# A change to a kernel

A Trainium2 kernel in raw Bass. Each change is traced through the code before it is run; then its result is given, and at the end why.

## The inputs

From the reference program:

~~~python
kernel_name = 'mk_gnn_resnorm_d2_gnn_r8_f4b518'
~~~

The reference program's inputs, by name, type and shape:

~~~text
x: float32 [6250, 160]
src: int32 [100000]
dst: int32 [100000]
edge_attr_10: float32 [100000, 10]
edge_attr_32: float32 [100000, 32]
edge_attr_4: float32 [100000, 4]
node_vec1: float32 [6250, 1]
L0_gnn_W1: float32 [64, 8, 64]
L0_gnn_W2: float32 [32, 8, 64]
L0_gnn_W3: float32 [64, 8, 32]
L0_gnn_W4: float32 [32, 8, 32]
L0_gnn_Wm: float32 [160, 160]
L0_gnn_bm: float32 [160]
L0_gnn_Wu: float32 [320, 160]
L0_gnn_bu: float32 [160]
L1_gnn_W_si0: float32 [64, 64]
L1_gnn_W_si1: float32 [32, 32]
L1_gnn_W_l1_0: float32 [64, 64]
L1_gnn_W_l1_1: float32 [32, 32]
L1_gnn_W_l2_00: float32 [64, 64]
L1_gnn_W_l2_10: float32 [32, 64]
L1_gnn_W_l2_01: float32 [64, 32]
L1_gnn_W_l2_11: float32 [32, 32]
L1_gnn_W_fc1: float32 [10, 100]
L1_gnn_W_fc2: float32 [100, 192]
~~~

## The kernel

This version passes the check below. Parts that the changes do not touch are left out, as marked.

~~~python
import math
from contextlib import ExitStack
import concourse.bass as bass
from concourse import mybir
F32 = mybir.dt.float32
I32 = mybir.dt.int32
BF16 = mybir.dt.bfloat16
ALU = mybir.AluOpType
ACT = mybir.ActivationFunctionType
AX = mybir.AxisListType
P = 128
NODES, EDGES = 6250, 100000
BLOCKS = 50
NODE_ROWS = BLOCKS * P
TILES = 784
PAD_NODE = NODES
CHUNK = 16
CHUNKS = TILES // CHUNK
WINDOW = 4
SPAN = 40
FAST_BLOCKS = -(-NODES // P)
TPB = 5
BLOCK_EDGES = TPB * P
HALF = BLOCK_EDGES // 2
SUB = 32
SUBS = P // SUB
TAIL = CHUNK * P
SMALL_BLOCKS = SUBS * FAST_BLOCKS
# ... lines 29 to 44 left out
K3 = 1.0 / math.sqrt(S * 8) / math.sqrt(2.0)
K4 = 1.0 / math.sqrt(V * 8) / math.sqrt(2.0)
class Chain:
    def __init__(self, eng, sem, base=0):
        self.eng, self.sem, self.base, self.n = eng, sem, base, 0
    def step(self, ins):
        self.n += 1
        return ins.then_inc(self.sem, 1)
    def settle(self):
        self.eng.wait_ge(self.sem, self.base + self.n)
# ... lines 55 to 61 stand in the diff
        for lead, fn in stages:
# ... lines 63 to 76 stand in the diff
def choose(eng, order, fast, slow):
    odd = eng.value_load(order[0:1, 0:1], min_val=0, max_val=1)
    with eng.If(odd == 0):
        fast(eng)
    with eng.Else():
        slow(eng)
class Shared:
    pass
def build_program(nc, t, out):
    ctx = ExitStack()
    with ctx:
# ... lines 88 to 99 left out
        v.placed = dram("placed", (FAST_BLOCKS * SLOTS, RW))
        v.sums1 = [dram(f"sums1_{r}", (TABLE_ROWS, UW)) for r in range(COPIES)]
        v.y_table = dram("y_table", (FAST_BLOCKS * P, D))
        v.block_start = nc.dram_tensor("block_start", (2 * P, 1), I32).ap()
        v.length_parts = nc.dram_tensor("length_parts", (30, TILES * P + TAIL), BF16).ap()
        v.chunk_group = nc.dram_tensor("chunk_group", (CHUNKS + 1, 1), I32).ap()
        v.tile_slot = nc.dram_tensor("tile_slot", (1, TILES + 4), I32).ap()
        v.split_rows = nc.dram_tensor("split_rows", (2, TILES * P), BF16).ap()
        v.tile_base = dram("tile_base", (CHUNKS, CHUNK))
# ... lines 109 to 134 left out
        v.before = sb("before", [P, P])
        v.earlier = sb("earlier", [P, CHUNK, CHUNK])
        v.held = [sb(f"held{k}", [P, FAST_BLOCKS]) for k in range(2)]
# ... lines 138 to 147 left out
        v.block_base = sb("block_base", [P, SMALL_BLOCKS])
# ... lines 149 to 155 left out
def setup_phase(nc, t, v):
    with ExitStack() as local:
# ... lines 158 to 181 left out
        with nc.Block() as block:
            @block.sync
            def _(sp):
                def load(dst, src):
                    n_loads[0] += 1
                    sp.dma_start(dst, src).then_inc(loaded, 16)
                load(v.w1[:], t["w1"])
                load(v.w3[:], t["w3"])
                load(v.w_node0[:], t["w_node0"])
                load(v.w_node1[:], t["w_node1"])
                for i in range(3):
                    load(v.w2[32 * i:32 * i + 32, :], t["w2"])
                    load(v.w4[32 * i:32 * i + 32, :], t["w4"])
                load(v.wm_t[:, 0, :], t["wm_t"][0:P, :])
                load(v.wm_t[0:32, 1, :], t["wm_t"][P:D, :])
                load(v.wu_bot[:, 0, :], t["wu_bot"][0:P, :])
                load(v.wu_bot[0:32, 1, :], t["wu_bot"][P:D, :])
                load(v.wu_s[:], t["wu_top"][0:S, :])
                load(v.wu_v[:], t["wu_top"][S:D, :])
                load(v.bu[:], t["bu"])
                load(v.w_out0[:], t["w_out0"])
                load(v.w_out1[:], t["w_out1"])
                load(v.fc1[:], t["fc1"])
                load(v.fc2[:], t["fc2"])
                load(v.src_int[:], t["src_cols"])
                load(v.dst_int[:], t["dst_cols"])
                load(v.a_col[:], t["a_cols"])
                sp.dma_start(lengths[:], t["e10_t"].rearrange("r e -> (r e)").rearrange("(p q) -> p q", p=P)).then_inc(lengths_in, 16)
                sp.wait_ge(zeroed, 2)
                for j in range(3):
                    for i in range(3):
                        load(fc1_all[32 * j + 10 * i:32 * j + 10 * i + 10, :], t["fc1"])
                load(v.w_post[0:S, 0:64], t["w_out0"][0:S, :])
                load(v.w_post[S:P, 64:96], t["w_out1"][0:S, :])
                for i in range(3):
                    load(v.w_post[32 * i:32 * i + 32, 96 + 32 * i:128 + 32 * i], t["w_out1"][S:96, :])
                load(v.w_post[96:128, 192:256], t["w_out0"][S:96, :])
                load(v.w_post[0:32, 256:320], t["w_out0"][S:96, :])
                load(v.w_post[32:64, 320:384], t["w_out0"][S:96, :])
                sp.wait_ge(zeroed, 3)
                sp.dma_start(v.placed.rearrange("(a s) d -> a s d", s=SLOTS)[:, LEAST:, :].rearrange("a (p r) d -> p a (r d)", p=P),
                             zeros[:].unsqueeze(1).broadcast_to([P, FAST_BLOCKS, TAIL_ROWS * RW // P])).then_inc(cleared, 16)
# ... lines 224 to 229 left out
            def _(pool):
# ... lines 231 to 234 left out
                pool.iota(v.block_base[:], [[SUB, SMALL_BLOCKS]], base=0, channel_multiplier=0, allow_small_or_imprecise_dtypes=True)
# ... lines 236 to 249 left out
            def _(dve):
# ... lines 251 to 297 left out
            def _(pe):
# ... lines 299 to 304 left out
def products_phase(nc, t, v):
    with ExitStack() as local:
# ... lines 307 to 316 left out
        hot = [v.sb(f"r_hot{k}", [P, FAST_BLOCKS, CHUNK], F32, local) for k in range(2)]
        count = [v.sb(f"r_count{k}", [P, FAST_BLOCKS], F32, local) for k in range(2)]
        ties = [v.sb(f"r_ties{k}", [P, CHUNK, CHUNK], F32, local) for k in range(2)]
        tied = [v.sb(f"r_tied{k}", [P, CHUNK], F32, local) for k in range(2)]
        picked = v.sb("r_picked", [P, CHUNK, FAST_BLOCKS], F32, local)
# ... lines 322 to 328 left out
        with nc.Block() as block:
            @block.gpsimd
            def _(pool):
                for k in range(2):
                    pool.memset(g[k][:], 0.0).then_inc(blank, 1)
                with pool.Fori(0, BLOCKS // 2) as i:
                    for k in range(2):
# ... lines 336 to 342 left out
                        chain.step(pool.tensor_tensor(tied[k][:], ties[k][:, :, 0:1].rearrange("p a b -> p (a b)"), ties[k][:, :, 1:2].rearrange("p a b -> p (a b)"), ALU.add))
            @block.sync
            def _(sp):
                sp.wait_ge(blank, 2)
                sp.sem_inc(g_free, 2)
                def load(i, k):
# ... lines 349 to 352 left out
                def store(i, k):
# ... lines 354 to 357 left out
                def landed(i, k):
                    sp.wait_ge(g_out[k], i * 16 + 16)
                    sp.sem_inc(g_free, 1)
                skewed(sp, BLOCKS, 2, (3, load), (1, store), (0, landed))
            @block.tensor
            def _(pe):
                pe.sem_inc(banks_full, 4)
                with pe.Fori(0, BLOCKS // 2) as i:
                    for k in range(2):
# ... lines 367 to 380 left out
                        pe.matmul(bank[7][:, 256:256 + FAST_BLOCKS], v.before[:], count[k][:], start=True, stop=False)
                        pe.matmul(bank[7][:, 256:256 + FAST_BLOCKS], v.ones[:], v.held[k][:], start=False, stop=True).then_inc(banks_full, 1)
# ... lines 383 to 387 left out
            def _(act):
                act.sem_inc(act_done, 2)
                with act.Fori(0, BLOCKS // 2) as i:
# ... lines 391 to 401 left out
            def _(dve):
                dve.sem_inc(dve_done, 2)
                dve.sem_inc(rank_chain, 8)
                with dve.Fori(0, BLOCKS // 2) as i:
                    for k in range(2):
# ... lines 407 to 411 left out
                        dve.tensor_tensor(hot[k][:], own.unsqueeze(1).broadcast_to([P, FAST_BLOCKS, CHUNK]),
                                          v.count_row[:, 0:FAST_BLOCKS].unsqueeze(2).broadcast_to([P, FAST_BLOCKS, CHUNK]), ALU.is_equal).then_inc(hot_ready, 1)
# ... lines 414 to 423 left out
                        dve.tensor_tensor(picked[:], hot[k][:].rearrange("p a t -> p t a"),
                                          bank[7][:, 256:256 + FAST_BLOCKS].unsqueeze(1).broadcast_to([P, CHUNK, FAST_BLOCKS]), ALU.mult).then_inc(dve_done, 1)
                        dve.wait_ge(dve_done, b * 2 + 4)
                        chain.step(dve.tensor_tensor(v.held[1 - k][:], v.held[k][:], count[k][:], ALU.add))
# ... lines 428 to 431 left out
                        chain.step(dve.scalar_tensor_tensor(v.slot[:, at], v.bucket[:, at], float(SLOTS), place[:], ALU.mult, ALU.add))
def windows_phase(nc, t, v):
    with ExitStack() as local:
        grid = v.sb("grid", [CHUNKS, CHUNK, P], I32, local)
        part_int = v.sb("part_int", [CHUNKS, 2, CHUNK * P], I32, local)
        part = v.sb("part", [CHUNKS, 2, CHUNK * P], BF16, local)
        misfit = v.sb("misfit", [FAST_BLOCKS, 4], F32, local)
        held_summed = v.sem("held_summed", local)
        misfit_ready = v.sem("misfit_ready", local)
        next_first = v.sb("next_first", [CHUNKS, 1], I32, local)
        falls = v.sb("falls", [CHUNKS, CHUNK * P], F32, local)
        fall = v.sb("fall", [CHUNKS, 4], F32, local)
# ... lines 444 to 462 left out
        small = v.sb("small", [CHUNKS, 8, CHUNK], F32, local)
        least, most, base, over, rel = (small[:, n, :] for n in range(5))
        ints = v.sb("ints", [CHUNKS, 3, CHUNK], I32, local)
        chunk = v.sb("chunk", [CHUNKS, 4], F32, local)
        chunk_int = v.sb("chunk_int", [CHUNKS, 2], I32, local)
        zero_int = v.sb("zero_int", [1, 1], I32, local)
        odd = v.sb("odd", [CHUNKS, 1], I32, local)
# ... lines 470 to 480 left out
        with nc.Block() as block:
            @block.sync
            def _(sp):
                sp.dma_start(grid[:], t["dst_rows"].rearrange("(c j) e -> c j e", j=CHUNK)).then_inc(grid_in, 16)
                sp.dma_start(next_first[:], t["dst_flat"][CHUNK * P:CHUNK * P * (CHUNKS + 1), :].rearrange("(c e) a -> c (e a)", c=CHUNKS)[:, 0:1], allow_slow_non_contiguous=True).then_inc(grid_in, 16)
                sp.dma_start(tile_last[:], t["dst_cols"][P - 1:P, :].broadcast_to([P, TILES])).then_inc(lasts_in, 16)
                sp.wait_ge(tables_ready, 1)
                sp.dma_start(v.chunk_group[0:CHUNKS, :], chunk_int[:, 0:1]).then_inc(tables_out, 16)
                sp.dma_start(v.chunk_group[CHUNKS:, :], zero_int[:]).then_inc(tables_out, 16)
# ... lines 490 to 494 left out
                for n in range(2):
                    sp.dma_start(v.split_rows[n, :].rearrange("(c e) -> c e", c=CHUNKS), part[:, n, :]).then_inc(tables_out, 16)
# ... lines 497 to 503 left out
            def _(pool):
# ... lines 505 to 512 left out
            def _(dve):
                chain = Chain(dve, chain_sem)
                chain.step(dve.memset(zero_int[:], 0))
                chain.step(dve.memset(zero_slots[:], 0))
                dve.wait_ge(lasts_in, 16)
                dve.wait_ge(iotas, 3)
                for n in range(4):
                    chain.step(dve.tensor_scalar(junk[:, n, :], tile_last[:], bound[:, n:n + 1], None, ALU.is_lt, ALU.add, accum_out=full_tiles[:, n:n + 1]))
# ... lines 521 to 524 left out
                for n, mask in enumerate((-64, 63)):
                    chain.step(dve.tensor_scalar(part_int[:, n, :], nodes, mask, None, ALU.bitwise_and))
# ... lines 527 to 529 left out
                chain.step(dve.tensor_reduce(least, grid[:], AX.X, ALU.min))
                chain.link(dve.tensor_reduce(most, grid[:], AX.X, ALU.max))
# ... lines 532 to 536 left out
                chain.step(dve.tensor_scalar(chunk_int[:, 0:1], chunk[:, 1:2], 0.25, None, ALU.mult))
                chain.link(dve.tensor_scalar(rel, base, chunk[:, 1:2], 0.25, ALU.subtract, ALU.mult))
                chain.step(dve.tensor_scalar(small[:, 5, :], rel, float(SPAN - WINDOW), 0.0, ALU.subtract, ALU.max))
                chain.link(dve.tensor_tensor(over, most, base, ALU.subtract))
                chain.link(dve.tensor_scalar(small[:, 6, :], over, float(4 * WINDOW - 1), 0.0, ALU.subtract, ALU.max))
                chain.link(dve.tensor_tensor(small[:, 7, :], small[:, 5, :], small[:, 6, :], ALU.add))
                chain.step(dve.tensor_reduce(chunk[:, 2:3], small[:, 7, :], AX.X, ALU.add))
# ... lines 544 to 546 left out
                chain.step(dve.tensor_scalar(chunk[:, 3:4], chunk_int[:, 1:2], float(SPAN), None, ALU.mult))
# ... lines 548 to 554 left out
                chain.step(dve.tensor_tensor(falls[:, 0:CHUNK * P - 1], nodes[:, 0:CHUNK * P - 1], nodes[:, 1:], ALU.is_gt))
                chain.link(dve.tensor_tensor(fall[:, 0:1], nodes[:, CHUNK * P - 1:], next_first[:], ALU.is_gt))
                chain.link(dve.tensor_reduce(fall[:, 1:2], falls[:, 0:CHUNK * P - 1], AX.X, ALU.max))
                chain.step(dve.tensor_tensor(fall[:, 2:3], fall[:, 0:1], fall[:, 1:2], ALU.add))
                dve.wait_ge(nodes_in, 64)
                for n in range(4):
                    chain.step(dve.tensor_scalar(junk[:, n, 0:P], edge_nodes[:, n, :], bound[:, n:n + 1], None, ALU.is_lt, ALU.add, accum_out=inside[:, n:n + 1]))
                chain.step(dve.tensor_scalar(full_tiles[:], full_tiles[:], float(TILES - 1), float(P), ALU.min, ALU.mult))
# ... lines 563 to 568 left out
                chain.step(dve.tensor_scalar(misfit[:, 0:1], violations[0:FAST_BLOCKS, 16:17], float(SLOTS), 0.0, ALU.subtract, ALU.max))
                chain.link(dve.tensor_scalar(misfit[:, 1:2], violations[0:FAST_BLOCKS, 16:17], -1.0, float(LEAST), ALU.mult, ALU.add))
# ... lines 571 to 577 left out
            def _(pe):
                pe.wait_ge(counted, 1)
                pe.matmul(violations[0:FAST_BLOCKS, 16:17], v.held[BLOCKS % 2][:], v.ones[:, 0:1], start=True, stop=True).then_inc(held_summed, 1)
                pe.wait_ge(excess_ready, 1)
                pe.wait_ge(misfit_ready, 1)
                pe.matmul(violations[0:1, 0:1], chunk[:, 2:3], v.ones[0:CHUNKS, 0:1], start=True, stop=False)
                pe.matmul(violations[0:1, 0:1], misfit[:, 3:4], v.ones[0:FAST_BLOCKS, 0:1], start=False, stop=True).then_inc(violations_summed, 1)
                for k in range(2):
                    pe.matmul(violations[0:1, 8:9], excess[:, k:k + 1], v.ones[:, 0:1], start=(k == 0), stop=False)
                pe.matmul(violations[0:1, 8:9], fall[:, 2:3], v.ones[0:CHUNKS, 0:1], start=False, stop=True).then_inc(order_summed, 1)
def normalise(dve, act_wait, chain, raw, stats, outs, signal, passed):
# ... lines 589 to 594 left out
    for out_view, in_view in outs:
        chain.step(dve.tensor_scalar(out_view, in_view, stats[:, 6:7], stats[:, 10:11], ALU.subtract, ALU.mult))
    chain.settle()
def layer0(nc, t, v):
    with ExitStack() as local:
        U = COPIES
        N = 4
# ... lines 602 to 606 left out
        placed_rows = [flat[:, ROWS * RW * k:ROWS * RW * (k + 1)].rearrange("p (j d) -> p j d", d=RW) for k in range(N)]
        tables = [flat[:, COPIES * MW * k:COPIES * MW * (k + 1)].rearrange("p (r d) -> p r d", d=MW) for k in range(N)]
# ... lines 609 to 624 left out
        each = lambda name, shape: [v.sb(f"{name}{k}", shape, F32, local) for k in range(N)]
# ... lines 626 to 657 left out
        loads = [v.sem(f"n_loads{k}", local) for k in range(N)]
        blocks_in = [v.sem(f"n_blocks_in{k}", local) for k in range(N)]
        stores = [v.sem(f"n_stores{k}", local) for k in range(N)]
# ... lines 661 to 677 left out
        with nc.Block() as block:
            def nodes_sync(sp, fast):
                sp.sem_inc(stored, N)
                def load_rows(i, k):
                    b = i * N + k
                    if fast:
# ... lines 684 to 689 left out
                def load(i, k):
                    at = bass.ds((i * N + k) * P, P)
                    sp.wait_ge(raw_chain, (i * N + k) * 3 + 1)
                    sp.dma_start(x[k][:], t["x"][at, :]).then_inc(loads[k], 16)
                    sp.dma_start(xs[k][:], t["x_t"][0:S, at]).then_inc(loads[k], 16)
                    sp.dma_start(xv[k][:], t["x_t"][S:D, at]).then_inc(loads[k], 16)
                def store(i, k):
                    sp.wait_ge(outs_ready, i * N + k + 3)
                    sp.dma_start(v.y_table[bass.ds((i * N + k) * P, P), :], y[k][:]).then_inc(stores[k], 16)
# ... lines 699 to 705 stand in the diff
                    if free is not None:
                        sp.wait_ge(expanded, free)
                    half = (c % 2) * SPAN
                    sp.dma_start(windows[:, bass.ds(half, SPAN), :],
                                 v.products.rearrange("(g n) (b c) -> (n b) g c", n=4, b=NB)[:, bass.ds(group, SPAN), :]).then_inc(chunk_landed, 16)
                def load_batch(i, h):
                    sp.wait_ge(built, i * CHUNK + 4 * h + 4)
                    edges = bass.ds(i * (CHUNK * P) + h * (4 * P), 4 * P)
                    sp.dma_start(id_rows[h][:], v.split_rows[:, edges]).then_inc(edges_in[h], 16)
                    for n in range(4):
                        sp.dma_start(features[h][32 * n:32 * n + 32, :, :].rearrange("p a b -> p (a b)"), t["e32_t"][:, edges]).then_inc(edges_in[h], 16)
                load_chunk(0)
                sp.wait_ge(chunk_landed, 16)
# ... lines 719 to 725 stand in the diff
                    for h in range(2):
                        load_batch(c + 1, h)
                    sp.wait_ge(chunk_landed, c * 16 + 32)
                    sp.sem_inc(chunk_ready, 1)
                for h in range(2, 4):
                    load_batch(CHUNKS - 1, h)
                sp.wait_ge(f_done, TILE_RING + TILES)
                sp.sem_inc(agg_full, N)
                nodes_sync(sp, True)
            def slow_sync(sp):
# ... lines 736 to 739 left out
                with sp.Fori(0, TILES // U) as i:
# ... lines 741 to 746 left out
                sp.sem_inc(sums_full, N)
                nodes_sync(sp, False)
            @block.sync
            def _(sp):
                choose(sp, v.scattered_order, fast_sync, slow_sync)
            def fast_gpsimd(pool):
                pool.sem_inc(f_done, TILE_RING)
                def scatter(i, k):
                    if k % TILE_RING == 0:
                        pool.wait_ge(slots_taken, i * 2 + k // TILE_RING + 1)
                    pool.wait_ge(copied, i * CHUNK + k + 5)
                    pool.sem_inc(passed, 1)
                    pool.indirect_dma_start(v.placed[:, :], bass.IndirectOffsetOnAxis(slots_now[k // TILE_RING][:, k % TILE_RING:k % TILE_RING + 1], 0),
                                            message[:, k % TILE_RING, :], None).then_inc(scattered[k % TILE_RING], 16)
# ... lines 761 to 767 stand in the diff
                def gather(i, k):
                    tile = i * U + k
                    pool.wait_ge(messages, tile + 1)
                    pool.wait_ge(idx_ready, tile + 1)
                    pool.sem_inc(passed, 1)
                    pool.indirect_dma_start(rows[k % 2].rearrange("p b d -> p (b d)"), None, v.products[:, :],
                                            bass.IndirectOffsetOnAxis(source_idx[k][:, 0:1], 0)).then_inc(rows_in[k], 16)
                def scatter(i, k):
                    tile = i * U + k
# ... lines 777 to 782 left out
                with pool.Fori(0, TILES // U) as i:
                    for k in range(U):
                        gather(i, k)
                        if k:
                            scatter(i, k - 1)
                    scatter(i, U - 1)
            @block.gpsimd
            def _(pool):
                choose(pool, v.scattered_order, fast_gpsimd, slow_gpsimd)
            def nodes_vector(dve, fast):
                dve.sem_inc(raw_chain, 3 * N)
                dve.sem_inc(outs_ready, 2)
                def select(i, k):
                    b = i * N + k
                    dve.wait_ge(blocks_in[k], i * 16 + 16)
                    dve.wait_ge(agg_full, b + N - 1)
# ... lines 799 to 803 left out
                def measure(i, k):
                    b = i * N + k
                    chain = Chain(dve, raw_chain, b * 3 + 3 * N)
# ... lines 807 to 812 left out
                def norm(i, k):
                    b = i * N + k
# ... lines 815 to 818 left out
                    chain.step(dve.tensor_scalar(xn_parts[k][:, 0:S], raw[k][:, 0:S], mean, scale, ALU.subtract, ALU.mult))
                    chain.step(dve.tensor_scalar(xn_parts[k][:, S:D].rearrange("p (i c) -> p i c", i=3),
# ... lines 821 to 823 left out
                def finish(i, k):
                    b = i * N + k
                    a = v.a_col[:, bass.ds(b, 1)]
                    dve.wait_ge(outs_full, b + 1)
                    dve.wait_ge(stored, b + 1)
                    out = p_out[k % 2]
                    parts = out[:, 128:320].rearrange("p (i w) -> p i w", i=3)
                    dve.tensor_scalar(y[k][:, 0:S], out[:, 0:S], a, None, ALU.mult)
                    dve.tensor_scalar(y[k][:, S:D].rearrange("p (i c) -> p i c", i=3), parts[:, :, 0:V], a, None, ALU.mult)
                    own = v.own[:, bass.ds(b, 1), :].rearrange("p a d -> p (a d)")
                    dve.scalar_tensor_tensor(own[:, 0:S], out[:, S:128], a, xn_parts[k][:, 0:S], ALU.mult, ALU.add)
# ... lines 835 to 841 stand in the diff
                dve.memset(message[:, :, D:MW], 1.0).then_inc(ones_set, 1)
                dve.sem_inc(built, 16)
                def build(i, k):
                    tile, h, q = i * CHUNK + k, k // 4, k % 4
                    if k % TILE_RING == 0:
                        dve.wait_ge(f_done, tile + 1)
                        dve.tensor_copy(slots_now[k // TILE_RING][:], v.slot[:, bass.ds(tile, TILE_RING)]).then_inc(slots_taken, 1)
                    dve.wait_ge(edges_in[h], i * 80 + 80)
                    dve.wait_ge(ids_spread, i * 4 + h + 1)
                    dve.wait_ge(expanded, tile + 13)
                    for j in range(WINDOW):
# ... lines 853 to 859 stand in the diff
                dve.memset(flat[:, 0:17 * MW], 0.0).then_inc(zeroed, 1)
                dve.memset(msg[:, :, D:MW], 1.0).then_inc(ones_set, 1)
                dve.wait_ge(ones_set, 1)
                dve.sem_inc(messages, 2)
                with dve.Fori(0, TILES // U) as i:
                    for k in range(U):
                        tile = i * U + k
                        chain = Chain(dve, prepared, tile * STEPS)
                        dve.wait_ge(scatter_done, tile + 1)
                        dve.tensor_copy(source_idx[k][:], v.dst_int[:, bass.ds(tile, 1)]).then_inc(idx_ready, 1)
# ... lines 870 to 873 left out
                        chain.step(dve.tensor_tensor(target_idx[k][:], dup[:, k:k + 1], v.src_col[:, bass.ds(tile, 1)], ALU.max))
# ... lines 875 to 881 left out
            def _(dve):
                choose(dve, v.scattered_order, fast_vector, slow_vector)
            def nodes_tensor(pe, fast):
                def sum_rows(i, k):
                    b = i * N + k
# ... lines 887 to 891 left out
                def turn_sums(i, k):
                    b = i * N + k
                    pe.wait_ge(loads[k], i * 48 + 48)
                    if fast:
# ... lines 896 to 907 left out
                    pe.wait_ge(raw_chain, b * 3 + 3 * N - 5)
# ... lines 909 to 911 left out
                def update(i, k):
                    pe.wait_ge(sums_turned, i * N + k + 3)
                    pe.matmul(p_h[k % 2], at_a[k][:], v.wmu_a[:], start=False, stop=False)
                    pe.matmul(p_h[k % 2], at_b[k][:], v.wmu_b[:], start=False, stop=True).then_inc(h_full, 1)
                def turn_xn(i, k):
                    b = i * N + k
# ... lines 918 to 920 left out
                    pe.transpose(p_xn[k % 2][0:S, 0, :], xn_parts[k][:, 0:S], v.ident[:])
                    for c in range(3):
                        last = pe.transpose(p_xn[k % 2][0:V, 1 + c, :], xn_parts[k][:, S + 32 * c:S + 32 * c + 32], v.ident[:])
                    last.then_inc(xn_full, 1)
                def outputs(i, k):
                    b = i * N + k
                    pe.wait_ge(xn_turned, b + 3)
                    pe.wait_ge(outs_ready, b + 1)
                    pe.matmul(p_out[k % 2][:, 0:128], xn_s[k][:], v.w_node0[:], start=True, stop=True)
                    for c in range(3):
# ... lines 931 to 937 stand in the diff
                slots = [0] * CHUNK
                def load_slots(i):
                    _, slots[:] = nc.values_load_multi_w_load_instructions(
                        v.tile_slot[:, bass.ds(i * CHUNK + 4, CHUNK)], engines=(mybir.EngineType.PE,), min_val=0, max_val=2 * SPAN - WINDOW)
                def spread_ids(i, k):
                    if k % 4:
                        return
                    h = k // 4
                    pe.wait_ge(edges_in[h], i * 80 + 80)
                    pe.wait_ge(built, i * CHUNK + 4 * h + 12)
                    pe.matmul(p_node[h % 2].rearrange("p a b -> p (a b)"), v.ones2[:], id_rows[h][:], start=True, stop=True).then_inc(ids_spread, 1)
                slots[CHUNK - 1] = pe.value_load(v.tile_slot[:, 3:4], min_val=0, max_val=2 * SPAN - WINDOW)
                pe.sem_inc(expanded, CHUNK)
                def expand(i, k):
                    tile, q = i * CHUNK + k, k % 4
                    slot = slots[(k - 1) % CHUNK]
                    pe.wait_ge(chunk_ready, i + 1)
                    pe.wait_ge(built, tile + 17)
                    pe.wait_ge(copied, tile + 1)
                    for j in range(WINDOW):
# ... lines 958 to 964 stand in the diff
                pe.sem_inc(sums_ready, U)
                with pe.Fori(0, TILES // U) as i:
                    for k in range(U):
                        tile = i * U + k
                        pe.wait_ge(messages, tile + 3)
                        pe.matmul(summed[k][:, 0:MW], same[:, k, :], msg[:, k, :], start=True, stop=True).then_inc(sums_ready, 1)
                pe.wait_ge(totals, TILES)
                nodes_tensor(pe, False)
            @block.tensor
            def _(pe):
                choose(pe, v.scattered_order, fast_tensor, slow_tensor)
            def nodes_scalar(act, fast):
                act.sem_inc(sums_turned, 2)
                act.sem_inc(xn_turned, 2)
                def copy_agg(i, k):
                    act.wait_ge(agg_full, i * N + k + N + 1)
                    act.copy(agg[k][:], p_agg[k % 2]).then_inc(agg_taken, 1)
                def copy_sums(i, k):
                    act.wait_ge(sums_full, i * N + k + (1 if fast else N + 1))
                    act.copy(at_a[k][:], p_turn[k % 2][:, 0, :])
                    act.copy(at_b[k][:], p_turn[k % 2][0:33, 1, :]).then_inc(sums_turned, 1)
                def root(i, k):
                    act.wait_ge(var_ready, i * N + k + 1)
                    act.activation(stats[k][:, 9:10], stats[k][:, 8:9], ACT.Sqrt).then_inc(rooted, 1)
                def copy_xn(i, k):
                    act.wait_ge(xn_full, i * N + k + 1)
# ... lines 991 to 997 stand in the diff
                act.sem_inc(copied, U)
                act.wait_ge(ones_set, 1)
                def copy_messages(i, k):
                    tile, q = i * CHUNK + k, k % 4
                    if q == 0:
                        act.wait_ge(f_done, tile + 4)
# ... lines 1004 to 1010 stand in the diff
                    for k in range(U):
                        tile = i * U + k
                        act.wait_ge(scatter_done, tile + 1)
                        act.wait_ge(sums_ready, tile + 5)
                        act.copy(total[:, k, :], summed[k][:, 0:MW]).then_inc(totals, 1)
                nodes_scalar(act, False)
            @block.scalar
            def _(act):
                choose(act, v.scattered_order, fast_scalar, slow_scalar)
def layer1_edges(nc, t, v):
    with ExitStack() as local:
# ... lines 1022 to 1039 left out
        sums_t = v.sb("sums_t", [P, 3, 4, SUBS, SUB], F32, local)
# ... lines 1041 to 1088 left out
        BODY = SUBS * TPB
        ALL = SMALL_BLOCKS * TPB
        def block_end(fn):
            def at(i, k):
                if k % TPB == TPB - 1:
                    fn(i, k // TPB, i * SUBS + k // TPB)
            return at
        def group_end(fn):
            def at(i, k):
                if k == BODY - 1:
                    fn(i)
            return at
        with nc.Block() as block:
            def fast_sync(sp):
                sp.sem_inc(hid_full, 4)
                sp.sem_inc(weighed, BODY)
                sp.wait_ge(padded, 2)
                def load_block(i, q):
                    b = i * SUBS + q
                    first = sp.value_load(v.block_start[bass.ds(b, 1), :], min_val=0, max_val=TILES * P)
                    edges = bass.ds(first, BLOCK_EDGES)
                    sp.wait_ge(weighed, b * TPB + TPB)
                    sp.sem_inc(passed_sp, 1)
                    sp.dma_start(b_rec[q][:].rearrange("p j a -> p (j a)"), t["records"][edges, :].rearrange("(p j) a -> p (j a)", p=P)).then_inc(rec_in[q], 16)
                    sp.wait_ge(hid_full, b * 2 + 2)
# ... lines 1114 to 1120 stand in the diff
                    for h in range(TABLE_ROWS // P // 3):
                        sp.dma_start(v.sums1[r].rearrange("(p a) d -> p (a d)", p=P)[:, h * 3 * UW:(h + 1) * 3 * UW],
                                     msg[:, 0:3, :, :].rearrange("p a g c -> p (a g c)")).then_inc(cleared, 16)
                with sp.Fori(0, TILES // U) as i:
                    for k in range(U):
                        tile = i * U + k
                        sp.wait_ge(sums_ready, tile + 1)
                        sp.dma_start(attr[:, k, :], t["e4_cols"][:, bass.ds(tile, 1), :].rearrange("p a b -> p (a b)")).then_inc(edges_in[k], 16)
                        sp.dma_start(lengths[:, k, :], t["e10_t"][:, bass.ds(tile * P, P)]).then_inc(edges_in[k], 16)
                        sp.dma_start(targets[:, k, :], t["dst_rows"][bass.ds(tile, 1), :].broadcast_to([P, P])).then_inc(edges_in[k], 16)
            @block.sync
            def _(sp):
                choose(sp, v.unblocked_order, fast_sync, slow_sync)
            def fast_gpsimd(pool):
                def gather(i, k):
                    q, j = k // TPB, k % TPB
                    if j == 0:
                        pool.wait_ge(rec_in[q], i * 16 + 16)
                    pool.wait_ge(weighed, i * BODY + k + BODY - R + 1)
# ... lines 1140 to 1146 stand in the diff
                def gather(i, k):
                    pool.wait_ge(sums_ready, i * U + k + 1)
                    pool.wait_ge(idx_ready, i * U + k + 1)
                    pool.sem_inc(passed, 1)
                    pool.indirect_dma_start(y[:, k, :], None, v.y_table[:, :],
                                            bass.IndirectOffsetOnAxis(source_idx[k][:, 0:1], 0)).then_inc(y_in[k], 16)
                def scatter(i, k):
                    pool.wait_ge(totals, i * U + k + 1)
                    pool.sem_inc(passed, 1)
                    pool.indirect_dma_start(v.sums1[k][:, :], bass.IndirectOffsetOnAxis(target_idx[k][:, 0:1], 0),
                                            total[:, k, :], None, compute_op=ALU.add).then_inc(scattered[k], 16)
                def landed(i, k):
                    pool.wait_ge(scattered[k], i * 16 + 16)
                    pool.sem_inc(scatter_done, 1)
                skewed(pool, TILES, U, (3, gather), (1, scatter), (0, landed))
            @block.gpsimd
            def _(pool):
                choose(pool, v.unblocked_order, fast_gpsimd, slow_gpsimd)
            def fast_vector(dve):
                for q in range(2):
                    dve.memset(b_lengths[q][:], 0.0).then_inc(padded, 1)
                def localise(i, q):
                    b = i * SUBS + q
                    dve.wait_ge(rec_in[q], i * 16 + 16)
                    dve.tensor_scalar(b_column[q][:], b_rec[q][:, :, 1], v.block_base[:, bass.ds(b, 1)], None, ALU.subtract).then_inc(columns, 1)
                def select(i, k):
                    q, j, r, tile = k // TPB, k % TPB, k % R, i * BODY + k
                    if j == 0:
                        dve.wait_ge(columns, i * SUBS + q + 1)
                    dve.wait_ge(added, tile + BODY - R + 1)
# ... lines 1177 to 1181 left out
                def tile_after(i, q):
                    i, q = i + (q + 1) // SUBS, (q + 1) % SUBS
                    return None if isinstance(i, int) and i * SUBS + q >= SMALL_BLOCKS else (i, q)
                def weigh(i, k):
                    r, tile = k % R, i * BODY + k
                    w = p_rad[k % 4]
                    dve.wait_ge(y_in[r], i * (16 * BODY // R) + 16 * (k // R) + 16)
# ... lines 1189 to 1194 left out
                def finish(i):
# ... lines 1196 to 1200 left out
                    whole = block_whole[:, S:D].rearrange("p (c i) -> p i c", i=3)
                    chain.step(dve.scalar_tensor_tensor(block_whole[:, 0:S], p_res[:, 0:S], a, own[:, 0:S], ALU.mult, ALU.add))
                    chain.link(dve.scalar_tensor_tensor(whole, p_res[:, S:D].rearrange("p (i c) -> p i c", i=3), a, vectors, ALU.mult, ALU.add))
                    dve.sem_inc(passed_dve, 1)
                    chain.step(dve.tensor_copy(own, block_whole[:]))
                    chain.link(dve.bn_stats(block_stats[:, 0:6], block_whole[:]))
                    dve.sem_inc(passed_dve, 1)
                    chain.link(dve.bn_aggr(block_stats[:, 6:8], block_stats[:, 0:6]))
                    dve.sem_inc(passed_dve, 1)
# ... lines 1210 to 1216 stand in the diff
                dve.sem_inc(parts_dve, 2)
                def prepare(i, k):
                    tile = i * U + k
                    chain = Chain(dve, prep_chain, tile * 3)
                    dve.wait_ge(scatter_done, tile + 1)
                    dve.wait_ge(edges_in[k], i * 48 + 48)
                    dve.wait_ge(sums_ready, tile + 1)
                    chain.link(dve.tensor_scalar(same[:, k, :], targets[:, k, :], v.dst_col[:, bass.ds(tile, 1)], None, ALU.is_equal))
                    dve.tensor_copy(source_idx[k][:], v.src_int[:, bass.ds(tile, 1)]).then_inc(idx_ready, 1)
                    chain.link(dve.tensor_tensor_reduce(out=scratch[:, k, :], in0=same[:, k, :], in1=v.dump_before[:], scale=1.0, scalar=0.0,
                                                        op0=ALU.mult, op1=ALU.max, accum_out=dup[:, k:k + 1]))
                    chain.step(dve.tensor_tensor(target_idx[k][:], dup[:, k:k + 1], v.dst_col[:, bass.ds(tile, 1)], ALU.max))
                def weigh(i, k):
# ... lines 1230 to 1238 left out
                    chain.step(dve.tensor_scalar(w2e[:, k, :], w[:, 128:160], e0, None, ALU.mult))
                    chain.link(dve.tensor_scalar(dot[:, k, 0, :], y1[:, 0, :], attr[:, k, 1:2], None, ALU.mult))
                    chain.step(dve.tensor_tensor(msg[:, k, 1:4, S:96], y1, w2e[:, k, :].unsqueeze(1).broadcast_to([P, 3, V]), ALU.mult))
# ... lines 1242 to 1245 left out
                skewed(dve, TILES, U, (1, prepare), (0, weigh))
            @block.vector
            def _(dve):
                choose(dve, v.unblocked_order, fast_vector, slow_vector)
            def fast_tensor(pe):
                pe.sem_inc(added, BODY)
# ... lines 1252 to 1254 left out
                def hide(i, k):
# ... lines 1256 to 1258 left out
                    b = i * SUBS + q
# ... lines 1260 to 1263 left out
                def radial(i, k):
                    q, j, tile = k // TPB, k % TPB, i * BODY + k
                    if j == 0:
                        pe.wait_ge(hid_done, (i * SUBS + q) * 2 + 3)
                    pe.wait_ge(weighed, tile + BODY - 3)
                    pe.matmul(p_rad[k % 4][:, 0:192], b_hidden[q % 2][:, j, :], v.fc2[:], start=True, stop=True).then_inc(rad_full, 1)
                def add_up(i, k):
                    q, j, r, tile = k // TPB, k % TPB, k % R, i * BODY + k
                    if j == 0:
                        pe.wait_ge(sums_taken, i * SUBS + q + 1)
                    pe.wait_ge(weighed, tile + BODY + 1)
                    pe.matmul(p_acc[q % 2][:, 0:MSG], f_hot[:, r, :, :].rearrange("p s n -> p (s n)"), f_msg[:, r, :],
                              start=(j == 0), stop=(j == TPB - 1)).then_inc(added, 1)
                def turn(i, q, b):
# ... lines 1278 to 1284 left out
                    pe.transpose(p_trans[0:64, 256:384], block_sums[q % 2][:, 256:320], v.ident[:]).then_inc(sums_turned, 1)
                def combine(i):
                    pe.wait_ge(turned_taken, i * SUBS + SUBS + 1)
                    pe.wait_ge(end_dve, i * 6 + 2)
                    def scaled_by(n, s, rows=P):
                        return sums_t[0:rows, n, s, :, :].rearrange("p b n -> p (b n)")
                    pe.matmul(p_res[:, 0:S], scaled_by(0, 0), v.w_post[:, 0:64], start=True, stop=False)
                    pe.matmul(p_res[:, S:D], scaled_by(1, 0), v.w_post[:, 96:192], start=False, stop=False)
                    for c in range(3):
                        pe.matmul(p_res[:, S + 32 * c:S + 32 * c + 32], scaled_by(0, 1 + c), v.w_post[:, 64:96], start=False, stop=False)
# ... lines 1295 to 1301 stand in the diff
                    pe.wait_ge(edges_in[k], i * 48 + 48)
                    pe.wait_ge(hidden_ready, i * U + k + 1)
                    pe.matmul(p_hid[k % 2][0:100, 0:P], v.fc1[:], lengths[:, k, :], start=True, stop=True).then_inc(hidden_psum, 1)
                def radial(i, k):
                    tile = i * U + k
                    pe.wait_ge(hidden_ready, tile + 3)
                    pe.wait_ge(parts_dve, tile + 1)
                    pe.matmul(p_w[k % 2][:, 0:192], hidden[:, k, :], v.fc2[:], start=True, stop=True).then_inc(rad_full, 1)
                def add_up(i, k):
                    tile = i * U + k
# ... lines 1312 to 1315 left out
                skewed(pe, TILES, U, (2, hide), (1, radial), (0, add_up))
            @block.tensor
            def _(pe):
                choose(pe, v.unblocked_order, fast_tensor, slow_tensor)
            def fast_scalar(act):
# ... lines 1321 to 1323 left out
                def rectify(i, k):
# ... lines 1325 to 1327 left out
                    b = i * SUBS + q
                    if c == 0:
                        act.wait_ge(rad_full, b * TPB + TPB)
                    act.wait_ge(hid_full, b * 2 + c + 5)
                    act.activation(b_hidden[q % 2][:, :, 64 * c:64 * c + 64], p_bhid[0:100, 0:HALF].rearrange("h (p j) -> h j p", j=TPB), ACT.Relu).then_inc(hid_done, 1)
                def take_sums(i, q, b):
                    act.wait_ge(added, b * TPB + TPB + BODY)
                    act.wait_ge(sums_turned, b + 1)
                    act.copy(block_sums[q % 2][:], p_acc[q % 2][:, 0:MSG]).then_inc(sums_taken, 1)
                def take_turned(i, q, b):
                    act.wait_ge(sums_turned, b + 3)
# ... lines 1339 to 1345 stand in the diff
                    tile = i * U + k
                    act.wait_ge(hidden_psum, tile + 1)
                    act.wait_ge(sums_ready, tile + 1)
                    act.activation(hidden[:, k, :], p_hid[k % 2][0:100, 0:P], ACT.Relu).then_inc(hidden_ready, 1)
                def weigh(i, k):
                    tile = i * U + k
                    act.wait_ge(prods, tile + 1)
                    act.activation(msg[:, k, 0, 0:S], prod[:, k, 0, :], ACT.Copy, scale=attr[:, k, 0:1])
                    for c in range(3):
                        last = act.activation(msg[:, k, 1 + c, 0:S], prod[:, k, 1, :], ACT.Copy, scale=attr[:, k, 1 + c:2 + c])
# ... lines 1356 to 1361 left out
                skewed(act, TILES, U, (3, rectify), (1, weigh), (0, copy_totals))
            @block.scalar
            def _(act):
                choose(act, v.unblocked_order, fast_scalar, slow_scalar)
def layer1_nodes(nc, t, v, out):
    with ExitStack() as local:
# ... lines 1368 to 1385 left out
        variance, deviation, scale = [v.sb(f"f_{name}", [P, FAST_BLOCKS], F32, local) for name in ("variance", "deviation", "scale")]
# ... lines 1387 to 1390 left out
        with nc.Block() as block:
            def blocks(eng, body):
                with eng.Fori(0, FULL // 2) as i:
# ... lines 1394 to 1417 left out
            def _(sp):
# ... lines 1419 to 1439 left out
            def _(pe):
# ... lines 1441 to 1454 left out
            def _(act):
                choose(act, v.unblocked_order, fast_scalar, slow_scalar)
            def fast_vector(dve):
                dve.tensor_scalar_add(variance[:], v.moments[:, 0:FAST_BLOCKS, 1], EPS).then_inc(spread_ready, 1)
# ... lines 1459 to 1465 left out
            def slow_vector(dve):
                def body(i, ks):
                    for k in ks:
# ... lines 1469 to 1473 left out
                        chain.step(dve.scalar_tensor_tensor(raw[k][:, 0:S], p_o[k][:, 0:S], a, own[:, 0:S], ALU.mult, ALU.add))
# ... lines 1475 to 1483 left out
            def _(dve):
# ... lines 1485 to 1531 left out
~~~

## The check

Each version is built for the chip and then run in the instruction-level simulator with its race detector on. The run must end, and the outputs must be finite and agree with the reference within bounds. A version can fail by a data race, a semaphore race, a deadlock, NaN or inf, wrong values, a read of memory that it has not written, or a refusal by the build. The simulator fills memory that was never written with NaN and refuses most reads of bytes that still belong to an earlier tile. The race detector takes semaphore waits and drains, with what follows from them, as order. Queue order serves between TensorE's matmuls and transposes, except in the row-tile case below; on another engine it does not order a compute instruction's write after an earlier compute instruction's read, whatever the distance. It also counts as data races, when nothing orders them, two engines on one PSUM bank and 32-partition quadrant, reads included; two matmuls from different row tiles of one tiling mode into one bank and quadrant; and two Pool instructions in which different Q7 cores both read or both write the same 16 partitions, the cores being counted from each operand's start partition. A wait on an engine's compute instruction covers its earlier compute instructions. Most reads of SBUF or PSUM bytes last written under another tensor's name are refused, padding included.

## Change 1, to the kernel above

~~~diff
--- before.py
+++ after.py
@@ -55,7 +55,19 @@
     def link(self, ins):
         self.step(ins)
         self.settle()
-def skewed(eng, tiles, unroll, *stages, at_body=None):
+def unrolled(eng, tiles, unroll, *stages, at_body=None):
+    most = max(lead for lead, _ in stages)
+    for step in range(-most, 0):
+        for lead, fn in stages:
+            if step + lead >= 0:
+                fn((step + lead) // unroll, (step + lead) % unroll)
+    for step in range(tiles):
+        if at_body and step % unroll == 0:
+            at_body(step // unroll)
+        for lead, fn in stages:
+            if step + lead < tiles:
+                fn((step + lead) // unroll, (step + lead) % unroll)
+def skewed(eng, tiles, unroll, *stages):
     most = max(lead for lead, _ in stages)
     loops = (tiles - max(most, 1)) // unroll
     for step in range(-most, 0):
@@ -63,14 +75,10 @@
             if step + lead >= 0:
                 fn((step + lead) // unroll, (step + lead) % unroll)
     with eng.Fori(0, loops) as i:
-        if at_body:
-            at_body(i)
         for k in range(unroll):
             for lead, fn in stages:
                 fn(i + (k + lead) // unroll, (k + lead) % unroll)
     for step in range(loops * unroll, tiles):
-        if at_body and step % unroll == 0:
-            at_body(step // unroll)
         for lead, fn in stages:
             if step + lead < tiles:
                 fn((step + lead) // unroll, (step + lead) % unroll)
@@ -699,7 +707,7 @@
                 def landed(i, k):
                     sp.wait_ge(stores[k], i * 16 + 16)
                     sp.sem_inc(stored, 1)
-                skewed(sp, FAST_BLOCKS, N, (6 if fast else 4, load_rows), (4, load), (1, store), (0, landed))
+                (unrolled if fast else skewed)(sp, FAST_BLOCKS, N, (6 if fast else 4, load_rows), (4, load), (1, store), (0, landed))
             def fast_sync(sp):
                 def load_chunk(c, free=None):
                     group = sp.value_load(v.chunk_group[bass.ds(c, 1), :], min_val=0, max_val=NODE_ROWS // 4 - SPAN)
@@ -719,7 +727,7 @@
                 sp.sem_inc(chunk_ready, 1)
                 for h in range(2):
                     load_batch(0, h)
-                with sp.Fori(0, CHUNKS - 1) as c:
+                for c in range(CHUNKS - 1):
                     for h in range(2, 4):
                         load_batch(c, h)
                     load_chunk(c + 1, c * CHUNK + CHUNK)
@@ -761,7 +769,7 @@
                 def landed(i, k):
                     pool.wait_ge(scattered[k % TILE_RING], i * 32 + 16 * (k // TILE_RING) + 16)
                     pool.sem_inc(f_done, 1)
-                skewed(pool, TILES, CHUNK, (3, scatter), (0, landed))
+                unrolled(pool, TILES, CHUNK, (3, scatter), (0, landed))
             def slow_gpsimd(pool):
                 pool.wait_ge(cleared, 16 * 3 * COPIES)
                 pool.sem_inc(scatter_done, U)
@@ -835,7 +843,7 @@
                     dve.scalar_tensor_tensor(own[:, S:D].rearrange("p (c i) -> p i c", i=3), parts[:, :, V:64], a,
                                              xn_parts[k][:, S:D].rearrange("p (i c) -> p i c", i=3), ALU.mult, ALU.add).then_inc(outs_ready, 1)
                 if fast:
-                    skewed(dve, FAST_BLOCKS, N, (4, select), (1, norm), (2, measure), (0, finish))
+                    unrolled(dve, FAST_BLOCKS, N, (4, select), (1, norm), (2, measure), (0, finish))
                 else:
                     skewed(dve, FAST_BLOCKS, N, (1, norm), (2, measure), (0, finish))
             def fast_vector(dve):
@@ -853,7 +861,7 @@
                         last = dve.scalar_tensor_tensor(spread[:, q, j, :], p_node[h % 2][:, q, :], v.window_node[:, j, bass.ds(tile, 1)],
                                                         features[h][:, q, :], ALU.is_equal, ALU.mult)
                     last.then_inc(built, 1)
-                skewed(dve, TILES, CHUNK, (0, build))
+                unrolled(dve, TILES, CHUNK, (0, build))
                 dve.wait_ge(expanded, CHUNK + TILES)
                 nodes_vector(dve, True)
             def slow_vector(dve):
@@ -931,7 +939,7 @@
                         last = pe.matmul(p_out[k % 2][:, 128 + 64 * c:192 + 64 * c], xn_v[k][:, c, :], v.w_node1[:], start=True, stop=True)
                     last.then_inc(outs_full, 1)
                 if fast:
-                    skewed(pe, FAST_BLOCKS, N, (4, sum_rows), (3, turn_sums), (2, update), (1, turn_xn), (0, outputs))
+                    unrolled(pe, FAST_BLOCKS, N, (4, sum_rows), (3, turn_sums), (2, update), (1, turn_xn), (0, outputs))
                 else:
                     skewed(pe, FAST_BLOCKS, N, (3, turn_sums), (2, update), (1, turn_xn), (0, outputs))
             def fast_tensor(pe):
@@ -958,7 +966,7 @@
                         last = pe.matmul(p_msg[q][:, 0:D], spread[:, q, j, :], windows[:, bass.ds(slot + j, 1), :].rearrange("p a b -> p (a b)"),
                                          start=(j == 0), stop=(j == WINDOW - 1))
                     last.then_inc(expanded, 1)
-                skewed(pe, TILES, CHUNK, (5, spread_ids), (1, expand), at_body=load_slots)
+                unrolled(pe, TILES, CHUNK, (5, spread_ids), (1, expand), at_body=load_slots)
                 pe.wait_ge(copied, U + TILES)
                 nodes_tensor(pe, True)
             def slow_tensor(pe):
@@ -991,7 +999,7 @@
                     act.copy(xn_s[k][:], p_xn[k % 2][0:S, 0, :])
                     act.copy(xn_v[k][:], p_xn[k % 2][0:V, 1:4, :]).then_inc(xn_turned, 1)
                 if fast:
-                    skewed(act, FAST_BLOCKS, N, (4, copy_agg), (3, copy_sums), (2, root), (1, copy_xn))
+                    unrolled(act, FAST_BLOCKS, N, (4, copy_agg), (3, copy_sums), (2, root), (1, copy_xn))
                 else:
                     skewed(act, FAST_BLOCKS, N, (3, copy_sums), (2, root), (1, copy_xn))
             def fast_scalar(act):
@@ -1004,7 +1012,7 @@
                         act.copy(message[:, k % TILE_RING:k % TILE_RING + 4, MW:RW], v.local[:, bass.ds(tile, 4)].unsqueeze(2))
                     act.wait_ge(expanded, tile + CHUNK + 1)
                     act.copy(message[:, k % TILE_RING, 0:D], p_msg[q][:, 0:D]).then_inc(copied, 1)
-                skewed(act, TILES, CHUNK, (1, copy_messages))
+                unrolled(act, TILES, CHUNK, (1, copy_messages))
                 nodes_scalar(act, True)
             def slow_scalar(act):
                 with act.Fori(0, TILES // U) as i:
@@ -1114,7 +1122,7 @@
                     sp.sem_inc(passed_sp, 1)
                     for n in range(3):
                         sp.dma_start(b_lengths[q % 2][32 * n:32 * n + 30, :], v.length_parts[:, edges]).then_inc(lengths_in[q % 2], 16)
-                skewed(sp, SMALL_BLOCKS, SUBS, (0, load_block))
+                unrolled(sp, SMALL_BLOCKS, SUBS, (0, load_block))
             def slow_sync(sp):
                 sp.wait_ge(zeroed, 1)
                 for r in range(COPIES):
@@ -1140,7 +1148,7 @@
                     pool.sem_inc(passed, 1)
                     pool.indirect_dma_start(f_y[:, k % R, :], None, v.y_table[:, :],
                                             bass.IndirectOffsetOnAxis(b_rec[q][:, j, 0:1], 0)).then_inc(y_in[k % R], 16)
-                skewed(pool, ALL, BODY, (0, gather))
+                unrolled(pool, ALL, BODY, (0, gather))
             def slow_gpsimd(pool):
                 pool.wait_ge(cleared, CLEARS)
                 pool.sem_inc(scatter_done, U)
@@ -1210,7 +1218,7 @@
                     chain.step(dve.tensor_copy(v.moments[:, bass.ds(i, 1), :].rearrange("p a d -> p (a d)"), block_stats[:, 6:8]))
                 dve.sem_inc(end_dve, 6)
                 localise(0, 0)
-                skewed(dve, ALL, BODY, (9, select), (8, weigh), (0, group_end(finish)))
+                unrolled(dve, ALL, BODY, (9, select), (8, weigh), (0, group_end(finish)))
             def slow_vector(dve):
                 dve.memset(msg[:], 0.0).then_inc(zeroed, 1)
                 dve.wait_ge(cleared, CLEARS)
@@ -1295,7 +1303,7 @@
                     pe.matmul(p_res[:, 0:S], scaled_by(1, 1), v.w_post[:, 192:256], start=False, stop=False)
                     pe.matmul(p_res[:, 0:S], scaled_by(2, 2, 64), v.w_post[0:64, 256:320], start=False, stop=False)
                     pe.matmul(p_res[:, 0:S], scaled_by(2, 3, 64), v.w_post[0:64, 320:384], start=False, stop=True).then_inc(combined, 1)
-                skewed(pe, ALL, BODY, (14, hide), (9, radial), (6, add_up), (4, block_end(turn)), (1, group_end(combine)))
+                unrolled(pe, ALL, BODY, (14, hide), (9, radial), (6, add_up), (4, block_end(turn)), (1, group_end(combine)))
             def slow_tensor(pe):
                 pe.sem_inc(sums_ready, U)
                 def hide(i, k):
@@ -1339,7 +1347,7 @@
                     act.wait_ge(combined, i + 1)
                     act.copy(sums_t[:, 0:2, :, q, :], p_trans[:, 0:256].rearrange("p (a s n) -> p a s n", a=2, s=4))
                     act.copy(sums_t[0:64, 2, :, q, :], p_trans[0:64, 256:384].rearrange("p (s n) -> p s n", s=4)).then_inc(turned_taken, 1)
-                skewed(act, ALL, BODY, (14, rectify), (5, block_end(take_sums)), (3, block_end(take_turned)))
+                unrolled(act, ALL, BODY, (14, rectify), (5, block_end(take_sums)), (3, block_end(take_turned)))
             def slow_scalar(act):
                 act.sem_inc(hidden_ready, 2)
                 def rectify(i, k):
~~~

### Trace

1. The hunks in diff order.
- A helper `unrolled` is added with the old signature including `at_body`. `skewed` loses `at_body` and its two call places.
- Layer 0 `nodes_sync`: `(unrolled if fast else skewed)`. It touches `x`, `xs`, `xv`, `y`, `loads`, `stores`, `stored`.
- `fast_sync`: `with sp.Fori(0, CHUNKS - 1) as c` becomes a Python range. It touches `windows`, `chunk_landed`, `chunk_ready`, `edges_in`, `features`, `id_rows`.
- `fast_gpsimd`, `fast_vector`, `fast_tensor` and `fast_scalar` of layer 0, and the fast branches of `nodes_vector`, `nodes_tensor` and `nodes_scalar`, swap `skewed` for `unrolled`.
- Layer 1 edges: the fast branches of sync, gpsimd, vector, tensor and scalar swap likewise.
No buffer, PSUM bank, semaphore or shape is declared or changed.

2. Does `unrolled` issue the same sequence? Take PE `(5, spread_ids), (1, expand)`, 784 tiles, unroll 16. The prologue runs steps -5..-1 in both helpers. The old loop count is (784 - 5)//16 = 48, so steps 0..767 were in the loop and 768..783 in the tail. Step 0: `at_body(0)`, then `spread_ids(0, 5)`, then `expand(0, 1)`; the same in both. Step 15: the old call was `fn(i + (15 + 1)//16, 0)`, that is `expand(i + 1, 0)`; the new call is `expand(16//16, 16%16)` = `expand(1, 0)`. Step 783: both guards drop lead 1, since 784 is not below 784. The sequence is equal, call for call.

3. SP `load_block`: SMALL_BLOCKS = 4 * 49 = 196, with 48 trips and a tail of 4; now 196 calls. `range(-0, 0)` is empty. The counts agree.

4. Layer 1, BODY = 4 * 5 = 20 and ALL = 196 * 5 = 980. With the largest lead 14, the old loop count was 966//20 = 48, and the tail ran steps 960..979. `group_end(finish)` fires at k == 19, giving i = 0..48, which is 49 calls for 49 blocks. `block_end` gives b = i * 4 + k//5, ending at 195. Both versions agree.

5. Does an integer `i` break a callback that expected a register value? The old prologue and tail already called every changed callback with integers: `step // unroll`. `tile_after` tests `isinstance(i, int)`: at i = 48, q = 3 it gives (49, 0), 196 >= 196, so None. For i = 3, q = 3 it gives (4, 0), 16 < 196, so a tuple, which is what the loop body returned. Its caller is left out, but the tail passed both outcomes. That suspicion has no remaining path.

6. Slots on PE. `slots[CHUNK - 1]` comes from column 3 and serves `expand(0, 0)`. At step s, `slots[(k - 1) % CHUNK]` is `slots[s % 16]`, loaded by `load_slots(s // 16)` from column s + 4. Step 15 uses `slots[15]`, column 19, for tile 16; step 16 reloads first and then uses column 20 for tile 17. The last load reads columns 48 * 16 + 4 = 772..787, inside TILES + 4 = 788. Because the list is overwritten in place at trace time, each matmul gets the values of its own trip. The indices are right.

7. The chunk loop, now c = 0..47. Trip 0: batches h = 2, 3 of chunk 0; `load_chunk(1, 16)` waits `expanded` >= 16; then batches 0 and 1 of chunk 1; then wait `chunk_landed` >= 32. Trip 24 waits `expanded` >= 400 and `chunk_landed` >= 416. Trip 47: `load_chunk(48, 768)`, wait 784, which is 49 chunks times 16. `free` is an integer, never None here, so the wait on `expanded` is kept. Half (c % 2) * SPAN alternates 0 and 40 as before. `for h in range(2, 4): load_batch(CHUNKS - 1, h)` follows unchanged.

8. Does removing back edges remove ordering? The removed `Fori` lines carry no semaphore instruction in the printed code. Every cross-engine order is a `wait_ge` inside a callback: `build` waits `f_done`, `edges_in`, `ids_spread` and `expanded`; `expand` waits `chunk_ready`, `built` and `copied`; `copy_messages` waits `f_done` and `expanded`. All remain with the same values. As a WAR sample: `spread[:, q]` is rewritten by `build(tile)` after `expanded` >= tile + 13. With `expanded` preset to 16, that means tile - 3 expansions finished, covering tile - 4, the previous user of q. For PSUM, `p_msg[q]` is rewritten after `copied` >= tile + 1; U is not printed, but that preset is unmoved. Closed by waits on both sides; whether `Fori` itself drains is not printed.

9. Immediates: are any now larger? The largest waits already stood in integer tails: `lengths_in` at 48 * 96 + 48 + 48 = 4704 and `edges_in` at 48 * 80 + 80 = 3920; `weighed` stood near 980 + BODY. No new immediate lies above the largest of these.

10. Static access bounds. `t["x"]` block 48 covers rows 6144..6271 and was already a tail call with an integer. Edge ranges end at 48 * 2048 + 3 * 512 + 512 = 100352 = TILES * P. Smaller indices are inside whenever the last one is.

11. The register question: `values_load_multi_w_load_instructions` was traced twice (body and tail), 32 values; now it is traced 49 times, 784 values on PE. `value_load` on SP goes from 8 to 196 calls in layer 1 and from 2 to 49 in layer 0. Can the registers hold them? Each slot set dies before the next `load_slots`, so at most 16 plus address arithmetic are live. The printed lines do not state the register count or when a value's register is reclaimed, and the Trainium skill does not say. SP's `first` lives across one `load_block` only. This stays open as a build risk without a printed failing line.

12. Program size: thousands more instructions per engine inside `If`. The skill's advanced-details page describes an instruction cache refilled in blocks, so length costs fetches, not correctness. `skewed(..., at_body=...)` has no caller left, so no Python argument error follows.

13. Weighing. Call order, arguments, waits and addresses are identical to the loop form, so no race, hang or wrong value follows. The riskiest new access is the matmul on `windows[:, bass.ds(slot + j, 1), :]`, with slots from 49 traced loads; `slots[:] =` at each step multiple of 16 closes its index. The residual risk is a build refusal over registers. The forecast is a pass.

Verdict before the run: it passes the check (chance of passing: 75 in 100).

### Result

The version passed the check. It also gave the right result on a Trainium2 chip.

## Why change 1 passed

A near version deadlocked:

~~~text
DeadlockException: Deadlock detected!
simulate(): machine quiescent with 17 timeline(s) still parked — deadlock:
  core 0 I-16905: parked on SemWait { wait: SyncWait { sync_type: semaphore, id: 144, ant_name: Some("built"), wait_mode: sem_ge_imm, wait_value: Some(18), wait_reg: None }, receive_overhead_ns: 12 }
  core 0 I-3619: parked on SemWait { wait: SyncWait { sync_type: semaphore, id: 146, ant_name: Some("copied"), wait_mode: sem_ge_imm, wait_value: Some(8), wait_reg: None }, receive_overhead_ns: 8 }
[cut]
~~~

From that version to this one:

~~~diff
--- before.py
+++ after.py
@@ -58,4 +58,8 @@
 def unrolled(eng, tiles, unroll, *stages, at_body=None):
     most = max(lead for lead, _ in stages)
+    for step in range(-most, 0):
+        for lead, fn in stages:
+            if step + lead >= 0:
+                fn((step + lead) // unroll, (step + lead) % unroll)
     for step in range(tiles):
         if at_body and step % unroll == 0:
~~~

The riskiest place is the start of `unrolled`. Stages with a lead must first run for the steps below zero, and `for step in range(-most, 0):` does that.

On PE, leads 5 and 1 make this prologue call `spread_ids(0, 0)`, `spread_ids(0, 4)` and `expand(0, 0)`. From step 0 the calls then match the old loop and tail one for one, with the same waits.

The near version lacks exactly those four lines. PE starts with `spread_ids(0, 5)`, which returns at `if k % 4:`, then with `expand(0, 1)`. That waits `built` >= 1 + 17 = 18, the value in the message. `built` holds only its preset 16, because `build(0, 0)` waits `ids_spread` >= 1. The first spread left would be `spread_ids(0, 8)` at step 3, behind the parked `expand` on PE. So PE and DVE wait on each other.

The `copied` >= 8 park is likely Pool's `scatter(0, 3)`, since 3 + 5 = 8; the passing version begins with `scatter(0, 0)` and waits 5.

The deciding rule comes from the code: a wait is met only if the increments it counts are issued. The near version on a chip is not run.

The trace in hindsight. Step 2 decided it, by checking that the prologue and the remaining calls are equal call for call; steps 3 to 7 support it.

Step 8 is false in "Every cross-engine order is a `wait_ge` inside a callback". Waits also stand outside callbacks, for example `act.wait_ge(ones_set, 1)`, `dve.wait_ge(expanded, CHUNK + TILES)` and the chunk loop's `sp.wait_ge(chunk_landed, c * 16 + 32)`. All of them are kept.

Step 5 leaned on a left-out caller of `tile_after`, and step 12's "not correctness" was a guess. The result settles step 11's register doubt for this kernel and shows that its unrolled loops need no drain from `Fori`, though not whether `Fori` drains; the chip run settles program length here.

To carry over. When a software-pipelined loop with stage leads is unrolled, write out the first calls of each engine and check that every prologue call still precedes the first wait that counts on it.
